# Extra TensorE matmuls in every phase of the attention stage's loop, to keep the array's clock up

A Trainium2 kernel in raw Bass, reviewed for correctness before it was run.

## The reference

~~~python
import numpy as np
import jax
import jax.numpy as jnp
def _softmax(x, axis=-1):
    return jax.nn.softmax(x, axis=axis)
def _gelu(x):
    return jax.nn.gelu(x, approximate=True)
def _silu(x):
    return jax.nn.silu(x)
def _sigmoid(x):
    return jax.nn.sigmoid(x)
def _layernorm(x, axis=-1, eps=1e-05):
    m = jnp.mean(x, axis=axis, keepdims=True)
    v = jnp.var(x, axis=axis, keepdims=True)
    return (x - m) / jnp.sqrt(v + eps)
def _scatter_add(tgt, idx, src, axis=0):
    return tgt.at[idx].add(src)
def _segment_sum(src, seg, n):
    return jax.ops.segment_sum(src, seg, n)
kernel_name = 'mk_gnn_preln_d2_gnn_r16_56b960'
def setup_inputs(seed: int=0):
    np.random.seed(seed)
    _w = jnp.asarray
    def _rec_inputs():
        import jax
        import jax.numpy as jnp
        _gk = jax.random.key(seed)
        x = -0.0003713 + 1 * jax.random.normal(jax.random.fold_in(_gk, 1), (6250, 256), jnp.float32)
        src = jax.random.randint(jax.random.fold_in(_gk, 2), (100000,), 0, 6250, jnp.int32)
        dst = jnp.minimum((6250 * jax.random.uniform(jax.random.fold_in(_gk, 3), (100000,)) ** 2.0).astype(jnp.int32), 99999)
        _o = jnp.argsort(dst, stable=True)
        src = src[_o]
        dst = dst[_o]
        edge_weight1 = jax.random.uniform(jax.random.fold_in(_gk, 13), (100000, 1), jnp.float32, 0.0, 1)
        node_vec1 = jax.random.uniform(jax.random.fold_in(_gk, 14), (6250, 1), jnp.float32, 0.0, 1)
        return (x, src, dst, edge_weight1, node_vec1)
    x, src, dst, edge_weight1, node_vec1 = _rec_inputs()
    def _L0_gnn_setup():
        import jax, jax.numpy as jnp
        import numpy as np
        N_NODES = 3125
        N_EDGES = 50000
        DIM = 256
        HEADS = 8
        DIM_OUT = 32
        key = jax.random.key(seed)
        ks = jax.random.split(key, 9)
        s = 1.0 / np.sqrt(DIM)
        inner = HEADS * DIM_OUT
        return {'x': jax.random.normal(ks[0], (N_NODES, DIM), dtype=jnp.float32), 'Wq': jax.random.uniform(ks[1], (DIM, inner), jnp.float32, -s, s), 'bq': jax.random.uniform(ks[2], (inner,), jnp.float32, -s, s), 'Wk': jax.random.uniform(ks[3], (DIM, inner), jnp.float32, -s, s), 'bk': jax.random.uniform(ks[4], (inner,), jnp.float32, -s, s), 'Wv': jax.random.uniform(ks[5], (DIM, inner), jnp.float32, -s, s), 'bv': jax.random.uniform(ks[6], (inner,), jnp.float32, -s, s), 'src': jax.random.randint(ks[7], (N_EDGES,), 0, N_NODES), 'dst': jax.random.randint(ks[8], (N_EDGES,), 0, N_NODES)}
    _L0_gnn_all = _L0_gnn_setup()
    _L0_gnn_in = {k: v for k, v in _L0_gnn_all.items() if k in ('Wq', 'bq', 'Wk', 'bk', 'Wv', 'bv')}
    del _L0_gnn_all
    def _L1_gnn_setup():
        import jax, jax.numpy as jnp
        import numpy as np
        C = 1.0
        K = 1.0 / C
        SQRTK = K ** 0.5
        EPS = 1e-07
        MIN_NORM = 1e-15
        MAX_NORM = 1000000.0
        NORM_FACTOR = 100.0
        def mink_dot(x, y):
            return -x[..., 0:1] * y[..., 0:1] + jnp.sum(x[..., 1:] * y[..., 1:], axis=-1, keepdims=True)
        def mink_norm(u):
            return jnp.sqrt(jnp.clip(mink_dot(u, u), EPS, None))
        def arcosh(t):
            return jnp.arccosh(jnp.clip(t, 1.0 + EPS, None))
        def proj(x):
            y = x[..., 1:]
            x0 = jnp.sqrt(K + jnp.sum(y * y, axis=-1, keepdims=True))
            return jnp.concatenate([x0, y], axis=-1)
        def proj_tan(u, x):
            ux = jnp.sum(x[..., 1:] * u[..., 1:], axis=-1, keepdims=True)
            u0 = ux / jnp.clip(x[..., 0:1], EPS, None)
            return jnp.concatenate([u0, u[..., 1:]], axis=-1)
        def expmap(u, x):
            normu = jnp.clip(mink_norm(u), None, MAX_NORM)
            theta = jnp.clip(normu / SQRTK, MIN_NORM, None)
            return proj(jnp.cosh(theta) * x + jnp.sinh(theta) * u / theta)
        def sqdist(x, y):
            theta = jnp.clip(-mink_dot(x, y) / K, 1.0 + EPS, None)
            return jnp.clip(K * arcosh(theta) ** 2, None, 50.0)
        def logmap(x, y):
            xy = jnp.clip(mink_dot(x, y) + K, None, -EPS) - K
            u = y + xy * x * C
            normu = jnp.clip(mink_norm(u), MIN_NORM, None)
            dist = jnp.sqrt(sqdist(x, y))
            return proj_tan(dist * u / normu, x)
        def logmap0(x):
            y = x[..., 1:]
            y_norm = jnp.clip(jnp.linalg.norm(y, axis=-1, keepdims=True), MIN_NORM, None)
            theta = jnp.clip(x[..., 0:1] / SQRTK, 1.0 + EPS, None)
            res = SQRTK * arcosh(theta) * y / y_norm
            return jnp.concatenate([jnp.zeros_like(x[..., 0:1]), res], axis=-1)
        def expmap0(u):
            y = u[..., 1:]
            y_norm = jnp.clip(jnp.linalg.norm(y, axis=-1, keepdims=True), MIN_NORM, None)
            theta = y_norm / SQRTK
            return proj(jnp.concatenate([SQRTK * jnp.cosh(theta), SQRTK * jnp.sinh(theta) * y / y_norm], axis=-1))
        N, E, D, EDGE_DIM = (625, 20000, 256, 1)
        key = jax.random.key(seed)
        ks = jax.random.split(key, 12)
        u = jnp.concatenate([jnp.zeros((N, 1), jnp.float32), 0.1 * jax.random.normal(ks[0], (N, D - 1), jnp.float32)], axis=-1)
        x = expmap0(u)
        distances = jax.random.uniform(ks[1], (E, EDGE_DIM), jnp.float32)
        edges = jax.random.randint(ks[2], (2, E), 0, N)
        node_mask = jnp.ones((N, 1), jnp.float32)
        edge_mask = jnp.ones((E, 1), jnp.float32)
        s = 0.02
        return {'x': x, 'distances': distances, 'edges': edges, 'node_mask': node_mask, 'edge_mask': edge_mask, 'att_w1': s * jax.random.normal(ks[3], (2 * D + EDGE_DIM, D), jnp.float32), 'att_b1': jnp.zeros((D,), jnp.float32), 'att_w2': s * jax.random.normal(ks[4], (D, 1), jnp.float32), 'att_b2': jnp.zeros((1,), jnp.float32), 'mlp_w1': s * jax.random.normal(ks[5], (D, D), jnp.float32), 'mlp_b1': jnp.zeros((D,), jnp.float32), 'mlp_w2': s * jax.random.normal(ks[6], (D, D), jnp.float32), 'mlp_b2': jnp.zeros((D,), jnp.float32)}
    _L1_gnn_all = _L1_gnn_setup()
    _L1_gnn_in = {k: v for k, v in _L1_gnn_all.items() if k in ('att_w1', 'att_b1', 'att_w2', 'att_b2', 'mlp_w1', 'mlp_b1', 'mlp_w2', 'mlp_b2')}
    del _L1_gnn_all
    return {'x': x, 'src': src, 'dst': dst, 'edge_weight1': edge_weight1, 'node_vec1': node_vec1, 'L0_gnn_Wq': _L0_gnn_in['Wq'], 'L0_gnn_bq': _L0_gnn_in['bq'], 'L0_gnn_Wk': _L0_gnn_in['Wk'], 'L0_gnn_bk': _L0_gnn_in['bk'], 'L0_gnn_Wv': _L0_gnn_in['Wv'], 'L0_gnn_bv': _L0_gnn_in['bv'], 'L1_gnn_att_w1': _L1_gnn_in['att_w1'], 'L1_gnn_att_b1': _L1_gnn_in['att_b1'], 'L1_gnn_att_w2': _L1_gnn_in['att_w2'], 'L1_gnn_att_b2': _L1_gnn_in['att_b2'], 'L1_gnn_mlp_w1': _L1_gnn_in['mlp_w1'], 'L1_gnn_mlp_b1': _L1_gnn_in['mlp_b1'], 'L1_gnn_mlp_w2': _L1_gnn_in['mlp_w2'], 'L1_gnn_mlp_b2': _L1_gnn_in['mlp_b2']}
def reference(x, src, dst, edge_weight1, node_vec1, L0_gnn_Wq, L0_gnn_bq, L0_gnn_Wk, L0_gnn_bk, L0_gnn_Wv, L0_gnn_bv, L1_gnn_att_w1, L1_gnn_att_b1, L1_gnn_att_w2, L1_gnn_att_b2, L1_gnn_mlp_w1, L1_gnn_mlp_b1, L1_gnn_mlp_w2, L1_gnn_mlp_b2):
    import jax
    import jax.numpy as jnp
    def _L0_gnn_ref(x, Wq, bq, Wk, bk, Wv, bv, src, dst):
        import jax, jax.numpy as jnp
        import numpy as np
        N_NODES = 3125
        N_EDGES = 50000
        DIM = 256
        HEADS = 8
        DIM_OUT = 32
        n = x.shape[0]
        q = (x @ Wq + bq).reshape(n, HEADS, DIM_OUT)
        k = (x @ Wk + bk).reshape(n, HEADS, DIM_OUT)
        v = (x @ Wv + bv).reshape(n, HEADS, DIM_OUT)
        scores = jnp.einsum('ehd,ehd->eh', q[src], k[dst]) / jnp.sqrt(jnp.asarray(DIM_OUT, dtype=x.dtype))
        m = jax.ops.segment_max(scores, dst, num_segments=n)
        m = jnp.where(jnp.isfinite(m), m, 0.0)
        e = jnp.exp(scores - m[dst])
        z = jax.ops.segment_sum(e, dst, num_segments=n)
        p = e / jnp.maximum(z[dst], 1e-16)
        out = jax.ops.segment_sum(v[src] * p[:, :, None], dst, num_segments=n)
        return out.reshape(n, HEADS * DIM_OUT)
    def _L1_gnn_ref(x, distances, edges, node_mask, edge_mask, att_w1, att_b1, att_w2, att_b2, mlp_w1, mlp_b1, mlp_w2, mlp_b2):
        import jax, jax.numpy as jnp
        import numpy as np
        C = 1.0
        K = 1.0 / C
        SQRTK = K ** 0.5
        EPS = 1e-07
        MIN_NORM = 1e-15
        MAX_NORM = 1000000.0
        NORM_FACTOR = 100.0
        def mink_dot(x, y):
            return -x[..., 0:1] * y[..., 0:1] + jnp.sum(x[..., 1:] * y[..., 1:], axis=-1, keepdims=True)
        def mink_norm(u):
            return jnp.sqrt(jnp.clip(mink_dot(u, u), EPS, None))
        def arcosh(t):
            return jnp.arccosh(jnp.clip(t, 1.0 + EPS, None))
        def proj(x):
            y = x[..., 1:]
            x0 = jnp.sqrt(K + jnp.sum(y * y, axis=-1, keepdims=True))
            return jnp.concatenate([x0, y], axis=-1)
        def proj_tan(u, x):
            ux = jnp.sum(x[..., 1:] * u[..., 1:], axis=-1, keepdims=True)
            u0 = ux / jnp.clip(x[..., 0:1], EPS, None)
            return jnp.concatenate([u0, u[..., 1:]], axis=-1)
        def expmap(u, x):
            normu = jnp.clip(mink_norm(u), None, MAX_NORM)
            theta = jnp.clip(normu / SQRTK, MIN_NORM, None)
            return proj(jnp.cosh(theta) * x + jnp.sinh(theta) * u / theta)
        def sqdist(x, y):
            theta = jnp.clip(-mink_dot(x, y) / K, 1.0 + EPS, None)
            return jnp.clip(K * arcosh(theta) ** 2, None, 50.0)
        def logmap(x, y):
            xy = jnp.clip(mink_dot(x, y) + K, None, -EPS) - K
            u = y + xy * x * C
            normu = jnp.clip(mink_norm(u), MIN_NORM, None)
            dist = jnp.sqrt(sqdist(x, y))
            return proj_tan(dist * u / normu, x)
        def logmap0(x):
            y = x[..., 1:]
            y_norm = jnp.clip(jnp.linalg.norm(y, axis=-1, keepdims=True), MIN_NORM, None)
            theta = jnp.clip(x[..., 0:1] / SQRTK, 1.0 + EPS, None)
            res = SQRTK * arcosh(theta) * y / y_norm
            return jnp.concatenate([jnp.zeros_like(x[..., 0:1]), res], axis=-1)
        def expmap0(u):
            y = u[..., 1:]
            y_norm = jnp.clip(jnp.linalg.norm(y, axis=-1, keepdims=True), MIN_NORM, None)
            theta = y_norm / SQRTK
            return proj(jnp.concatenate([SQRTK * jnp.cosh(theta), SQRTK * jnp.sinh(theta) * y / y_norm], axis=-1))
        row, col = (edges[0], edges[1])
        N = x.shape[0]
        x_tangent = logmap0(x)
        x_local_tangent = logmap(x[row], x[col])
        x_local_self_tangent = logmap(x, x)
        cat = jnp.concatenate([x_tangent[row], x_tangent[col], distances], axis=-1)
        h = jax.nn.silu(cat @ att_w1 + att_b1)
        att = jax.nn.sigmoid(h @ att_w2 + att_b2) * edge_mask
        agg = jax.ops.segment_sum(x_local_tangent * att, row, num_segments=N) / NORM_FACTOR
        mlp_out = jax.nn.silu(agg @ mlp_w1 + mlp_b1) @ mlp_w2 + mlp_b2
        out = x_local_self_tangent + mlp_out
        support_t = proj_tan(out, x)
        return expmap(support_t, x)
    edge_index = jnp.stack([src, dst])
    h = jnp.maximum(_layernorm(x, axis=-1), 0.0)
    x = x + _L0_gnn_ref(h, L0_gnn_Wq, L0_gnn_bq, L0_gnn_Wk, L0_gnn_bk, L0_gnn_Wv, L0_gnn_bv, src, dst)
    h = jnp.maximum(_layernorm(x, axis=-1), 0.0)
    x = x + _L1_gnn_ref(h, edge_weight1, edge_index, node_vec1, edge_weight1, L1_gnn_att_w1, L1_gnn_att_b1, L1_gnn_att_w2, L1_gnn_att_b2, L1_gnn_mlp_w1, L1_gnn_mlp_b1, L1_gnn_mlp_w2, L1_gnn_mlp_b2)
    return x
_drawn_inputs = setup_inputs
def setup_inputs(seed=0):
    import zlib
    import numpy as np
    out = dict(_drawn_inputs(seed))
    spreads = {'L1_gnn_att_b1': (0.0, 0.8), 'L1_gnn_mlp_b1': (0.0, 0.1), 'L1_gnn_mlp_b2': (0.0, 0.1)}
    factors = {'L0_gnn_bq': 8.0, 'L1_gnn_att_w1': 8.0, 'L1_gnn_att_w2': 8.0}
    for name, (base, spread) in spreads.items():
        noise = np.random.default_rng([zlib.crc32(name.encode()), seed]).standard_normal(out[name].shape)
        drawn = base * np.exp(spread * noise) if base else spread * noise
        out[name] = jnp.asarray(drawn.astype(out[name].dtype))
    for name, factor in factors.items():
        out[name] = (out[name] * factor).astype(out[name].dtype)
    return out
~~~

## The kernel before

This version passed the check below.

Parts that the change does not touch are left out, as marked.

~~~python
import itertools
import math
from contextlib import ExitStack
import concourse.bass as bass
from concourse import mybir
F32 = mybir.dt.float32
BF16 = mybir.dt.bfloat16
I32 = mybir.dt.int32
I16 = mybir.dt.int16
ALU = mybir.AluOpType
ACT = mybir.ActivationFunctionType
AX = mybir.AxisListType
P = 128
NODES, DIM, HEADS = 6250, 256, 8
DH = DIM // HEADS
EDGES = 100000
SPAN = 2
ROWS = P - 1
STRIPES = (slice(0, P - 16), slice(P - 16, ROWS))
NB = -(-NODES // ROWS)
NP_ = NB * ROWS
ET = -(-EDGES // (SPAN * P)) * SPAN
PAD_NODE = NP_ - 1
STEPS = -(-(ET + NB - 1) // 16) * 16
SCOL = -(-STEPS // P)
SP_ = SCOL * P
HD = DH + 1
AW = HEADS * HD
TW = DIM + 1
BIG = 1e30
NOWHERE = 65536.0
EPS = 1e-7
FAR = 50.0
SCORE = 1.0 / math.sqrt(DH)
G = 8
# ... lines 36 to 45 left out
class Stage(ExitStack):
# ... lines 47 to 49 left out
    def sem(self, name):
        handle = self.enter_context(self.nc.semaphore(f"{self.tag}_{name}"))
        self.sems.append(handle)
        return handle
    def gather_sem(self, m, name):
        return m.ctx.enter_context(self.nc.semaphore(f"{self.tag}_{name}"))
# ... lines 56 to 67 left out
def consts(nc, m):
    with Stage(nc, "consts") as ctx:
        sem = ctx.sem
        pool_done, load_done = sem("const_pool"), sem("const_load")
        with nc.Block() as block:
            @block.gpsimd
            def _(pool):
                ln = Links(pool, pool_done)
                ln.mark(nc.gpsimd.iota(m.ramp[:, :], pattern=[[1, P]], base=0, channel_multiplier=0,
                                       allow_small_or_imprecise_dtypes=True))
                ln.mark(nc.gpsimd.iota(m.lane[:, :], pattern=[[0, 1]], base=0, channel_multiplier=1,
                                       allow_small_or_imprecise_dtypes=True))
                ln.mark(nc.gpsimd.iota(m.step_no[:, :], pattern=[[P, SCOL]], base=0, channel_multiplier=1,
                                       allow_small_or_imprecise_dtypes=True))
                ln.mark(nc.gpsimd.memset(m.ones[:, :], 1.0))
                ln.mark(nc.gpsimd.memset(m.minus[:, :], -1.0))
                ln.mark(nc.gpsimd.iota(m.minus_lane[:, :], pattern=[[0, 1]], base=0, channel_multiplier=-1,
                                       allow_small_or_imprecise_dtypes=True))
                ln.mark(nc.gpsimd.memset(m.ident[:, :], 0.0))
                ln.wait()
                pool.sem_inc(m.nothing, 1)
# ... lines 89 to 92 left out
                ln.wait()
                ln.mark(nc.gpsimd.affine_select(out=m.ident[:, :], in_=m.ident[:, :], compare_op=ALU.not_equal, fill=1.0,
                                                base=0, pattern=[[-1, P]], channel_multiplier=1))
                ln.wait()
RT = -(-ET // P)
FULL = ET // P
WORD = 13
TOP = 1 << 17
LOW, HIGH = 7, 17
LEVELS = range(LOW + 1, HIGH + 1)
WIDE = 1 << (HIGH - LOW)
N_SUB = LOW * (LOW + 1) // 2 + sum(level for level in LEVELS)
PART = (1 << 16) // ROWS
# ... lines 106 to 131 left out
PEN = P + 4
def steps_cols(span):
    return -(-(ET // span + NB - 1) // P)
PRE, FIRST_SLOT = 12, G * 2 * DIM
PRE_GROUPS = -(-PRE // G)
RB = 10
ROUNDS = NB // RB
assert ROUNDS * RB == NB
class Products:
    HALF = RB // 2
    STATS = ((0, 4), (4, 8), (8, 12), (12, 16), (16, 20), (20, 20), (20, 23), (23, 26), (26, 28), (28, 30))
    UNITS = 7
    def __init__(self, nc, m, ctx):
        sb = lambda n, s, d=F32: ctx.enter_context(nc.sbuf_tensor(f"qkv_{n}", s, d))
        pb = lambda n, s: ctx.enter_context(nc.psum_tensor(f"qkv_{n}", s, F32))
# ... lines 147 to 226 left out
    def vector(self, dve, g):
        V = self.nc.vector
# ... lines 229 to 232 left out
    def turn(self, pe, n):
# ... lines 234 to 237 left out
        for c in range(2):
            last = self.nc.tensor.transpose(self.pt[:, n % 2, c * P:(c + 1) * P], self.x[:, g % 2, b, c * P:(c + 1) * P], self.m.ident[:, :])
        last.then_inc(self.turned, 1)
    def product(self, bank, n, w):
        TE = self.nc.tensor
        TE.matmul(bank, self.ones3[:, :], self.bias3[:, w * DIM:(w + 1) * DIM], start=True, stop=False)
        for c in range(2):
            last = TE.matmul(bank, self.hT[:, n % 4, c, :], self.wts[:, w, c, :], start=False, stop=(c == 1))
        return last
    def tensor(self, pe, count):
# ... lines 248 to 302 left out
    def scalar(self, act, count):
        A = self.nc.scalar
# ... lines 305 to 325 left out
class Order:
    def __init__(self, nc, m, ctx, tag, key_in, other_in, weighed, e):
        sb = lambda n, s, d: ctx.enter_context(nc.sbuf_tensor(f"{tag}_{n}", s, d))
# ... lines 329 to 331 left out
        SC = steps_cols(SPAN)
# ... lines 333 to 351 left out
DST_COLS, DST_ROWS = (0, 0, 1, 1, 1, 1, 1, 1, 1, 1), 1
SRC_FIRST, SRC_COLS, SRC_ROWS = (1, 6), (0, 0, 0, 0, 0, 1, 1, 1, 1, 1), 2
ACT_FIRST = (1, 1, 1, 1, 1, 0, 2, 2, 2, 1, 0, 0, 2, 3, 2, 2, 3, 2, 2, 3, 2, 2, 3, 2, 2, 3, 2, 2)
ACT_ROWS = (2, 2, 1, 2, 3, 2, 0)
ACT_COLS_FULL = (2, 2, 2, 1, 0, 2)
FINISH_AT = {1: 1, 2: 2, 5: 3, 7: 4, 9: 5}
def sort_both(nc, m, by_dst, by_src):
    with Stage(nc, "sorts") as ctx:
        sb = lambda n, s, d: ctx.enter_context(nc.sbuf_tensor(f"sort_{n}", s, d))
        pb = lambda n, s: ctx.enter_context(nc.psum_tensor(f"sort_{n}", s, F32))
        sem = ctx.sem
        guest = Products(nc, m, ctx)
        D = Order(nc, m, ctx, "by_dst", m.in_dst, m.in_src, False, by_dst)
        S = Order(nc, m, ctx, "by_src", m.in_src, m.in_dst, True, by_src)
        SC, N = steps_cols(SPAN), steps_cols(SPAN) * P * SPAN * P
# ... lines 367 to 384 left out
        END = N_SUB % 2
        FIRST = LOW * (LOW + 1) // 2
        HALVES = ((0, 4), (4, RT))
# ... lines 388 to 392 left out
        with nc.Block() as block:
            @block.sync
            def _(sp):
# ... lines 396 to 438 left out
                for n, first in enumerate((P - 1, P + SPAN * P)):
                    ends = D.e.marks[0:1, first:first + N].rearrange("o (j s x) -> s (o j) x", s=P, x=SPAN * P)
                    sp.dma_start(D.edge[:, n, :], ends[:, :, 0], allow_slow_non_contiguous=True).then_inc(D.edge_in, 16)
                store_cols(D)
                sp.wait_ge(D.penned, 1)
# ... lines 444 to 463 left out
            def _(dve):
                V = nc.vector
# ... lines 466 to 492 left out
                def network(o, between):
# ... lines 494 to 537 left out
                    for level in range(1, LOW + 1):
                        in_rows(1 << level, True)
                        for q in range(level - 1, 0, -1):
                            in_rows(1 << q, False)
# ... lines 542 to 579 left out
                def finish(o, step):
# ... lines 581 to 583 left out
                    if step == 0:
# ... lines 585 to 588 left out
                        sm.do(V.scalar_tensor_tensor(stp[:, 5, :], blk_i[:, :], 0.0, stp[:, 4, :], ALU.add, ALU.add))
                        sm.tt(spread[:, :, :], m.ident[:, :].unsqueeze(1).to_broadcast([P, RT, P]), bcast(stp[:, 5, :], P), ALU.mult)
                        dve.sem_inc(o.ready, 1)
                    elif step == 1:
# ... lines 593 to 643 left out
                    else:
# ... lines 645 to 647 left out
                        NE = ALU.not_equal
# ... lines 649 to 688 left out
            def _(pe):
                T = nc.tensor
                def turn(o, n):
# ... lines 692 to 696 left out
                    for half, (u, v) in enumerate(HALVES):
                        if not o.weighed:
                            pe.wait_ge(o.dv, halves_done[n][half])
                        for j in range(u, v):
                            last = T.transpose(pk[:, half, (j - u) * P:(j - u + 1) * P], (kr if to_cols else kc)[a][:, j * P:(j + 1) * P], m.ident[:, :])
                        last.then_inc(o.k_turned, 1)
                    if o.weighed:
                        pe.wait_ge(o.wv, 2 * done)
                        for half, (u, v) in enumerate(HALVES):
                            for j in range(u, v):
                                last = T.transpose(pw[:, half, (j - u) * P:(j - u + 1) * P], (wr if to_cols else wc)[a][:, j * P:(j + 1) * P], m.ident[:, :])
                            last.then_inc(o.w_turned, 1)
                def sums(o):
                    pe.wait_ge(o.ready, 1)
                    for j in range(RT):
                        last = T.matmul(ps[:, j // 4, (j % 4) * P:(j % 4 + 1) * P], m.ones[:, :], spread[:, j, :], start=True, stop=True)
                    last.then_inc(o.summed, 1)
                def offsets(o):
                    pe.wait_ge(o.placed, 1)
                    T.transpose(ps[0:SC, 0, 0:P], o.stp[:, 3, 0:SC], m.ident[:, :])
                    T.transpose(ps[0:SC, 0, P:2 * P], o.stp[:, 1, 0:SC], m.ident[:, :]).then_inc(o.summed, 1)
                def turn_parts(o, to, rows_of):
                    for i in range(SPAN):
                        spot = place(to, SPAN, i, SC)
                        for j in range(SC):
                            last = T.transpose(spot[:, j * P:(j + 1) * P], rows_of(j, i), m.ident[:, :])
                        last.then_inc(o.turned, 1)
                def all_parts(o):
# ... lines 725 to 748 left out
            def _(act):
                A = nc.scalar
# ... lines 751 to 846 left out
def mid_stage(nc, m):
    with Stage(nc, "mid") as ctx:
        sb = lambda n, s, d=F32: ctx.enter_context(nc.sbuf_tensor(f"mid_{n}", s, d))
        pb = lambda n, s: ctx.enter_context(nc.psum_tensor(f"mid_{n}", s, F32))
        sem = ctx.sem
        HALF = RB // 2
# ... lines 853 to 874 left out
        NEGM, VAR, ROOT, RSTD, SHIFT = range(5)
        L_ = lambda g, j: ln_st[:, g % 2, j, :]
        STEPS_ = ROUNDS + 2
        with nc.Block() as block:
# ... lines 879 to 912 left out
            def _(dve):
                V = nc.vector
# ... lines 915 to 917 left out
                S_ = lambda j: st[:, j, :]
# ... lines 919 to 966 left out
                Z_, A_, R_, LN, Q_, QQ, SER, X_ = (S_(j) for j in range(9, 17))
# ... lines 968 to 1044 left out
            def _(act):
                A = nc.scalar
                S_ = lambda j: st[:, j, :]
# ... lines 1048 to 1122 left out
            def _(pe):
                T = nc.tensor
                pe.wait_ge(w_in, 48)
                pe.wait_ge(cleared, 1)
                def turn(n):
# ... lines 1128 to 1131 left out
                    for c in range(2):
                        last = T.transpose(pt[:, n % 2, c * P:(c + 1) * P], hm[:, g % 2, b, c * P:(c + 1) * P], m.ident[:, :])
                    last.then_inc(turned, 1)
                turn(0)
# ... lines 1136 to 1147 left out
def fin_stage(nc, m):
    with Stage(nc, "fin") as ctx:
        sb = lambda n, s, d=F32: ctx.enter_context(nc.sbuf_tensor(f"fin_{n}", s, d))
        pb = lambda n, s: ctx.enter_context(nc.psum_tensor(f"fin_{n}", s, F32))
        sem = ctx.sem
        HALF = RB // 2
# ... lines 1154 to 1179 left out
        LATE = 11
        SLOTS = NB + LATE + 8
# ... lines 1182 to 1187 left out
        with nc.Block() as block:
# ... lines 1189 to 1223 left out
            def _(dve):
                V = nc.vector
                ln = Links(dve, dv)
                sm = Small(dve, V, ln)
                S_ = lambda j: st[:, j, :]
# ... lines 1229 to 1358 left out
            def _(act):
                A = nc.scalar
                S_ = lambda j: st[:, j, :]
# ... lines 1362 to 1430 left out
            def _(pe):
                T = nc.tensor
                pe.wait_ge(made, 4)
                pe.wait_ge(bias_in, 16)
                def turn(n, rows, pt_half, turned, evac):
                    if n >= 2:
                        pe.wait_ge(evac, n - 1)
                    for c in range(2):
                        last = T.transpose(pt[:, 2 * pt_half + n % 2, c * P:(c + 1) * P], rows[:, c * P:(c + 1) * P], m.ident[:, :])
                    last.then_inc(turned, 1)
                def project(n, bank, hT_, layer, proj):
                    T.matmul(bank, ones3[:, :], bias[:, layer * DIM:(layer + 1) * DIM], start=True, stop=False)
                    for c in range(2):
                        last = T.matmul(bank, hT_[:, n % 4, c, :], wts[:, layer, c, :], start=False, stop=(c == 1))
# ... lines 1445 to 1476 left out
SUPER = ET // SPAN + NB - 1
SG = G // SPAN
WSTEPS = P // HEADS
WG = WSTEPS // G
WINDOWS = SUPER * SPAN // WSTEPS
AGROUPS = WINDOWS * WG
RING = 5
LAG = WG + 1
BODY = RING * WG
AROUNDS = AGROUPS // BODY
# ... lines 1487 to 1516 left out
def attention(nc, m, edges):
    with Stage(nc, "at") as ctx:
        sb = lambda n, s, d=F32: ctx.enter_context(nc.sbuf_tensor(f"at_{n}", s, d))
        pb = lambda n, s: ctx.enter_context(nc.psum_tensor(f"at_{n}", s, F32))
        sem = ctx.sem
        SLOT = G * 2 * DIM
# ... lines 1523 to 1526 left out
        COLS = BODY
# ... lines 1528 to 1546 left out
        out = pb("out", [P, 2, 512])
        pT = pb("pT", [P, 512])
        ps = pb("ps", [P, 512])
        bc_in = [sem(f"bc_in{h}") for h in range(2)]
# ... lines 1551 to 1561 left out
            w = t.plus(-WG)
            return w if w.exists() else None
        with nc.Block() as block:
            @block.sync
            def _(sp):
                def fetch_col(t):
                    if not t.exists() or t.static and t.n < PRE_GROUPS:
                        return
                    if t.plus(-COLS).exists():
                        sp.wait_ge(hot_in, t.plus(-COLS).n + 1)
                        sp.wait_ge(weighed, 2 * t.plus(-COLS).n + 2)
                    sp.dma_start(col[:, t.h, :, :], edges.cols[:, bass.ds(t.n * G, G), :]).then_inc(col_in[t.h], 16)
                def fetch_marks(t):
                    if t.plus(-2).exists():
                        sp.wait_ge(kx_in, t.plus(-2).n * SG + SG)
                    sp.dma_start(hotT[:, t.h % 2, :], edges.lk[:, bass.ds(t.n * (G * P), G * P)].to_broadcast([P, G * P])).then_inc(bc_in[t.h % 2], 16)
                def fetch(t):
                    fetch_col(t.plus(PRE_GROUPS + 1))
                    if not t.static or t.n:
                        fetch_marks(t)
                    if t.h % WG == 0:
                        if t.plus(-BODY).exists():
                            sp.wait_ge(readied, t.plus(-BODY).window * 3 + 3)
                        sp.dma_start(pens[:, t.wslot, :],
                                     edges.pens[bass.ds(t.window * WSTEPS, WSTEPS), :].unsqueeze(1).to_broadcast([WSTEPS, HEADS, PEN])).then_inc(pen_in[t.wslot], 16)
                        sp.dma_start(breaks[:, t.wslot, :, :],
                                     edges.pens[bass.ds(t.window * WSTEPS, WSTEPS), P + 1:P + 3].unsqueeze(0).to_broadcast([HEADS, WSTEPS, 2])).then_inc(pen_in[t.wslot], 16)
                fetch_marks(Turn(0, 0))
                sp.dma_start(off[:, :], edges.off[0:1, 0:SUPER]).then_inc(c_in, 16)
                sp.dma_start(blk[:, :], edges.blk[0:1, 0:1 + SUPER].to_broadcast([P, 1 + SUPER])).then_inc(c_in, 16)
                fetch_col(Turn(0, PRE_GROUPS))
                each_turn(sp, fetch, 0)
            @block.gpsimd
            def _(pool):
                def gather_rows(t):
                    done = max(0, PRE - t.n * G) if t.static else 0
                    if done >= G:
                        return
                    if t.static and t.n == 3:
                        pool.wait_ge(m.late_near, 16)
                        pool.wait_ge(m.late_lines, 16 * (4 + steps_cols(SPAN)))
                    pool.wait_ge(col_in[t.h], (t.i + 1) * 16)
                    pool.sem_inc(m.nothing, 1)
                    for k in range(done, G):
                        if k % (G // 2) == 0 and t.plus(-RING).exists():
                            pool.wait_ge(weighed, 2 * t.plus(-RING).n + 1 + k // (G // 2))
                            pool.sem_inc(m.nothing, 1)
                        pool.indirect_dma_start(out=ring[t.slot][:, k, :], out_offset=None, in_=m.d_qv,
                                                in_offset=bass.IndirectOffsetOnAxis(ap=col[:, t.h, k, 0:1], axis=0)).then_inc(got[t.slot], 16)
                each_turn(pool, gather_rows, 0)
            @block.tensor
            def _(pe):
                TE = nc.tensor
                pe.wait_ge(c_in, 32)
                pe.wait_ge(made, 7)
                starts = Starts(pe, "at_pe", off, (NB - 1) * AW, 2)
                def near(t, p):
                    if not t.exists():
                        return
                    if p % 2 == 0:
                        starts.fetch(t.n * SG + p, 2)
                    at = starts.values(p % 2, 1)[0]
                    if p == 0:
                        pe.wait_ge(hotT_in, t.n + 1)
                    before = t.plus(-1)
                    if before.exists():
                        pe.wait_ge(mixed, before.n * SG + p + 1)
                    for k in range(SPAN):
                        last = TE.matmul(kx[:, p, k * DIM:(k + 1) * DIM], hotT[:, t.h % 2, (SPAN * p + k) * P:(SPAN * p + k + 1) * P],
                                         m.keys[:, bass.ds(at, DIM)], start=True, stop=True)
                    last.then_inc(kx_in, 1)
                def sums(t, p):
                    if not t.exists():
                        return
                    if p == 0:
                        pe.wait_ge(hot_in, t.n + 1)
                        pe.wait_ge(z_in, t.n + 1)
                    if p % 2 == 0:
                        pe.wait_ge(weighed, 2 * t.n + p // 2 + 1)
                    if p >= 2:
                        pe.wait_ge(summed, t.n * SG + p - 1)
                    elif t.plus(-1).exists():
                        pe.wait_ge(summed, t.plus(-1).n * SG + p + 3)
                    for k in range(SPAN):
                        j = SPAN * p + k
                        last = TE.matmul(out[:, p % 2, 0:AW], hot[:, t.h % 2, j, :], pv[:, t.h % 2, j].rearrange("p h d -> p (h d)"),
                                         start=(k == 0), stop=(k == SPAN - 1))
                    last.then_inc(out_in, 1)
                def chain(t, w, p):
                    n = w.window
                    if p == 0:
                        pe.wait_ge(scored, 2 * t.n)
                        if w.plus(-WG).exists():
                            pe.wait_ge(cleared, n)
                        TE.transpose(pT[:, 0:P], sc.rearrange("p k h -> p (k h)"), m.ident[:, :]).then_inc(t1_in, 1)
                    if p == 1:
                        pe.wait_ge(ended, n + 1)
                        if w.plus(-WG).exists():
                            pe.wait_ge(fac_in, n)
                        TE.matmul(ps[0:HEADS, 0:2 * WSTEPS], sel[:, :], ends.rearrange("p v k -> p (v k)"), start=True, stop=True).then_inc(m1_in, 1)
                    if p == 2:
                        pe.wait_ge(carried, 2 * n + 2)
                        both = carry[:, 0:2 * (WSTEPS + 2)].rearrange("h (v k) -> h v k", v=2)[:, :, 0:WSTEPS]
                        TE.matmul(ps[:, 4 * WSTEPS:6 * WSTEPS].rearrange("p (v k) -> p v k", v=2), selT.rearrange("h k g -> h (k g)"), both,
                                  start=True, stop=True).then_inc(m2_in, 1)
                    if p == 3:
                        pe.wait_ge(cleared, n + 1)
                        TE.transpose(ps[:, P:2 * P], shifted[:, :], m.ident[:, :]).then_inc(t2_in, 1)
                        pe.wait_ge(readied, 3 * n + 3)
                        TE.matmul(ps[:, 2 * P:2 * P + HEADS], first[:, :], scale[:, :], start=True, stop=True).then_inc(m3_in, 1)
                def period(t):
                    w = window_of(t)
                    old = t.plus(-LAG - 1)
                    for p in range(SG):
                        sums(old, p)
                        near(t if p < 2 else t.plus(1), (p + 2) % SG)
                        if w:
                            chain(t, w, p)
                near(Turn(0, 0), 0)
                near(Turn(0, 0), 1)
                each_turn(pe, period, LAG + 1)
            @block.scalar
            def _(act):
                A = nc.scalar
                one = m.ones[:, 0:1]
                def hot_columns(t):
                    if not t.exists():
                        return
                    act.wait_ge(bc_in[t.h % 2], t.turns(2) * 16)
                    A.activation(hotT[:, t.h % 2, :], hotT[:, t.h % 2, :], ACT.Abs, bias=m.minus_lane[:, 0:1]).then_inc(far_cols, 1)
                    act.wait_ge(far_cols, t.n + 1)
                    A.activation(hotT[:, t.h % 2, :], hotT[:, t.h % 2, :], ACT.Relu, scale=-1.0, bias=one).then_inc(hotT_in, 1)
                def hot_rows(t):
                    if not t.exists():
                        return
                    act.wait_ge(col_in[t.h], (t.i + 1) * 16)
                    if t.plus(-2).exists():
                        act.wait_ge(out_in, t.plus(-2).n * SG + SG)
                    for k in range(G):
                        A.activation(hot[:, t.h % 2, k, :], m.ramp[:, :], ACT.Abs, scale=-1.0,
                                     bias=col[:, t.h, k, 1:2].bitcast(F32)).then_inc(far_rows, 1)
                    act.wait_ge(far_rows, t.n * G + G)
                    A.activation(hot[:, t.h % 2], hot[:, t.h % 2], ACT.Relu, scale=-1.0, bias=one).then_inc(hot_in, 1)
                def weights(w):
                    n = w.window
                    act.wait_ge(m3_in, n + 1)
                    act.wait_ge(t2_in, n + 1)
                    if w.plus(-BODY).exists():
                        act.wait_ge(weighed, 2 * (w.plus(-BODY).n + WG))
                    A.activation(pw[:, w.wslot].rearrange("p k h -> p (k h)"), ps[:, P:2 * P], ACT.Exp, scale=SCORE).then_inc(p_in, 1)
                    if w.plus(-WG).exists():
                        act.wait_ge(summed, w.plus(-WG).n * SG + 1)
                    A.activation(fac[:, :], ps[:, 2 * P:2 * P + HEADS], ACT.Exp, scale=SCORE).then_inc(fac_in, 1)
                def weight_sums(t):
                    if not t.exists():
                        return
                    act.wait_ge(p_in, t.window + 1)
                    k0 = (t.h % WG) * G
                    A.copy(pv[:, t.h % 2, :, :, DH], pw[:, t.wslot, k0:k0 + G, :]).then_inc(z_in, 1)
                def period(t):
                    hot_columns(t.plus(1))
                    hot_rows(t.plus(-LAG))
                    weight_sums(t.plus(-LAG))
                    w = window_of(t)
                    if w:
                        weights(w)
                hot_columns(Turn(0, 0))
                each_turn(act, period, LAG + 1)
            @block.vector
            def _(dve):
                V = nc.vector
                halves = m.ident[:, :].rearrange("p (k h) -> p k h", h=HEADS)
                V.tensor_reduce(pick[:, :], halves, axis=AX.X, op=ALU.add).then_inc(made, 1)
                V.tensor_reduce(sel[:, :], halves.rearrange("p k h -> p h k"), axis=AX.X, op=ALU.add).then_inc(made, 1)
                V.tensor_copy(selT[:, :, :], m.ident[0:HEADS, 0:HEADS].unsqueeze(1).to_broadcast([HEADS, WSTEPS, HEADS])).then_inc(made, 1)
                V.memset(carry[:, :], -BIG).then_inc(made, 1)
                V.memset(m.area[:, 0:DIM], 0.0).then_inc(made, 1)
                V.memset(m.area.rearrange("p (b a) -> p b a", a=AW)[:, :, DIM:AW], 0.0).then_inc(made, 1)
                dve.wait_ge(c_in, 32)
                V.tensor_tensor(keep[:, :], blk[:, 1:1 + SUPER], blk[:, 0:SUPER], ALU.is_equal).then_inc(made, 1)
                dve.wait_ge(made, 7)
                starts = Starts(dve, "at_dve", off, (NB - 1) * AW, SG)
                HEAD0, TAIL0 = 0, WSTEPS + 2
                def weigh(t, half):
                    if not t.exists():
                        return
                    if half == 0:
                        dve.wait_ge(p_in, t.window + 1)
                        if t.plus(-2).exists():
                            dve.wait_ge(out_in, t.plus(-2).n * SG + SG)
                    k = slice(half * (G // 2), (half + 1) * (G // 2))
                    k0 = (t.h % WG) * G + half * (G // 2)
                    V.tensor_tensor(pv[:, t.h % 2, k, :, 0:DH], ring[t.slot][:, k, DIM:2 * DIM].rearrange("p k (h d) -> p k h d", d=DH),
                                    pw[:, t.wslot, k0:k0 + G // 2, :].unsqueeze(3).to_broadcast([P, G // 2, HEADS, DH]), ALU.mult).then_inc(weighed, 1)
                def rescale(t, at):
                    dve.wait_ge(fac_in, t.window + 1)
                    block_at = m.acc_l0[:, bass.ds(at, AW)].rearrange("p (h d) -> p h d", d=HD)
                    if t.plus(-1).exists():
                        dve.wait_ge(summed, t.n * SG)
                    V.tensor_tensor(block_at, block_at, bcast(fac[:, :], HD), ALU.mult).then_inc(rescaled, 1)
                    dve.wait_ge(rescaled, t.window + 1)
                def mult(t, p):
                    if not t.exists():
                        return
                    if p == 0:
                        dve.wait_ge(got[t.slot], t.turns(RING) * (16 * G))
                    if p % 2 == 0 and t.plus(-1).exists():
                        dve.wait_ge(scored, 2 * t.n - 1 + p // 2)
                    dve.wait_ge(kx_in, t.n * SG + p + 1)
                    V.tensor_tensor(prod[:, SPAN * p:SPAN * p + SPAN, :], ring[t.slot][:, SPAN * p:SPAN * p + SPAN, 0:DIM],
                                    kx[:, p, :].rearrange("p (a d) -> p a d", a=SPAN), ALU.mult).then_inc(mixed, 1)
                def score(t, half):
                    if not t.exists():
                        return
                    k = slice(half * (G // 2), (half + 1) * (G // 2))
                    k0 = (t.h % WG) * G + half * (G // 2)
                    dve.wait_ge(mixed, t.n * SG + (half + 1) * (SG // 2))
                    if t.h % WG == 0 and half == 0 and t.plus(-1).exists():
                        dve.wait_ge(t1_in, t.window)
                    V.tensor_reduce(sc[:, k0:k0 + G // 2, :].rearrange("p k h -> p (k h)"), prod[:, k, :].rearrange("p k (h d) -> p (k h) d", d=DH),
                                    axis=AX.X, op=ALU.add).then_inc(scored, 1)
                def add(t, p, at):
                    if not t.exists():
                        return
                    dve.wait_ge(out_in, t.n * SG + p + 1)
                    row = m.acc_l0[:, bass.ds(at[p], AW)]
                    if p or t.plus(-1).exists():
                        dve.wait_ge(summed, t.n * SG + p)
                    V.scalar_tensor_tensor(row, row, keep[:, bass.ds(t.n * SG + p, 1)], out[:, p % 2, 0:AW], ALU.mult, ALU.add).then_inc(summed, 1)
                def runs_alone(w):
# ... lines 1792 to 1794 left out
                    dve.wait_ge(t1_in, n + 1)
                    V.tensor_tensor_scan(runs[:, 0, :], pen[:, 0:P], pT[:, 0:P], -BIG, ALU.add, ALU.max).then_inc(ran, 1)
                    V.tensor_tensor_scan(runs[:, 1, ::-1], pen[:, 1:P + 1][:, ::-1], pT[:, 0:P][:, ::-1], -BIG, ALU.add, ALU.max).then_inc(ran, 1)
                    dve.wait_ge(ran, 4 * n + 2)
                    V.tensor_tensor(ends[:, :, :], pick[:, :].unsqueeze(1).to_broadcast([P, 2, WSTEPS]),
# ... lines 1800 to 1808 left out
                def maxima(w):
# ... lines 1810 to 1816 left out
                    dve.wait_ge(came_in, 2 * n + 1)
                    V.tensor_tensor_scan(runs[:, 0, :], pen[:, 0:P], pT[:, 0:P], came[:, 0:1], ALU.add, ALU.max).then_inc(ran, 1)
                    dve.wait_ge(came_in, 2 * n + 2)
                    V.tensor_tensor_scan(runs[:, 1, ::-1], pen[:, 1:P + 1][:, ::-1], pT[:, 0:P][:, ::-1], came[:, 1:2], ALU.add, ALU.max).then_inc(ran, 1)
                    dve.wait_ge(ran, 4 * n + 4)
                    V.tensor_tensor(top[:, :], runs[:, 0, :], runs[:, 1, :], ALU.max).then_inc(topped, 1)
                    dve.wait_ge(topped, n + 1)
                    V.tensor_tensor(shifted[:, :], pT[:, 0:P], top[:, :], ALU.subtract).then_inc(cleared, 1)
                    V.scalar_tensor_tensor(drop[:, :], carry[:, HEAD0:HEAD0 + 1], pen[0:HEADS, 0:1], top[0:HEADS, 0:1], ALU.add, ALU.subtract).then_inc(readied, 1)
                    dve.wait_ge(readied, 3 * n + 2)
                    V.tensor_scalar(scale[:, :], m.ident[0:HEADS, 0:HEADS], drop[:, 0:1], None, ALU.mult).then_inc(readied, 1)
                    V.tensor_copy(carry[:, HEAD0:HEAD0 + 1], carry[:, HEAD0 + WSTEPS:HEAD0 + WSTEPS + 1]).then_inc(taken, 1)
                def period(t):
# ... lines 1830 to 1855 left out
XB = DIM + 2
XW = XB + DIM
def messages(nc, m, edges):
    with Stage(nc, "ms") as ctx:
        sb = lambda n, s, d=F32: ctx.enter_context(nc.sbuf_tensor(f"ms_{n}", s, d))
        pb = lambda n, s: ctx.enter_context(nc.psum_tensor(f"ms_{n}", s, F32))
        sem = ctx.sem
        PAIRS, DSLOT, LATE = 10, G * TW, WG + 2
# ... lines 1864 to 1872 left out
        WSLOTS = BODY // WG
# ... lines 1874 to 1878 left out
        SQ, AL, FARM = (given[:, v] for v in range(3))
        DD, Q, E, A, R, ROOT, U, NN, EX, Z, LN, S, OWN = (work[:, v, :] for v in range(13))
        T, DEN, FLAG = Q, DD, U
# ... lines 1882 to 1915 left out
        with nc.Block() as block:
# ... lines 1917 to 1949 left out
            def _(pool):
                GP = nc.gpsimd
                PER = 10
# ... lines 1953 to 2022 left out
            def _(pe):
                TE = nc.tensor
                pe.wait_ge(c_in, 80)
                starts = Starts(pe, "ms_pe", off, (NB - 1) * TW, 2)
                def near(t, p):
# ... lines 2028 to 2044 left out
                    for k in range(SPAN):
                        rows = hotT[:, t.h % 2, (SPAN * p + k) * P:(SPAN * p + k + 1) * P]
                        TE.matmul(near_a[:, (SPAN * p + k) % 4, 0:TW], rows, m.tab_a[:, bass.ds(at, TW)], start=True, stop=True)
                        last = TE.matmul(near_c[:, p % 2, k * DIM:(k + 1) * DIM], rows, m.tab_c[:, bass.ds(at, DIM)], start=True, stop=p % 2 == 0)
                        if p % 2:
                            last = TE.matmul(near_c[:, p % 2, k * DIM:(k + 1) * DIM], m.ident[:, :], far_rows(t, p)[:, k, XB:XW],
                                             start=False, stop=True)
                    last.then_inc(near_in, 1)
                def sums(t, p):
# ... lines 2054 to 2061 left out
                    for k in range(SPAN):
                        j = SPAN * p + k
                        last = TE.matmul(out[:, p % 2, 0:TW], hot[:, j, :], dd[t.slot][:, j, 0:TW], start=(k == 0), stop=(k == SPAN - 1))
                    last.then_inc(out_in, 1)
                def period(t):
# ... lines 2067 to 2074 left out
            def _(act):
                AC = nc.scalar
# ... lines 2077 to 2131 left out
            def _(dve):
                V = nc.vector
                PER = 13
# ... lines 2135 to 2252 left out
_INS = ["x", "src", "dst", "edge_weight1", "L0_gnn_Wq", "L0_gnn_bq", "L0_gnn_Wk", "L0_gnn_bk", "L0_gnn_Wv", "L0_gnn_bv",
        "L1_gnn_att_w1", "L1_gnn_att_b1", "L1_gnn_att_w2", "L1_gnn_att_b2", "L1_gnn_mlp_w1", "L1_gnn_mlp_b1",
        "L1_gnn_mlp_w2", "L1_gnn_mlp_b2"]
_OUTS = [((NODES, DIM), "float32")]
def program(nc, ins, out):
# ... lines 2258 to 2261 left out
    with ExitStack() as ctx:
        sb = lambda n, s, d=F32: ctx.enter_context(nc.sbuf_tensor(n, s, d))
        m.ctx = ctx
        dr = lambda n, s, d=F32: nc.dram_tensor(n, s, d).ap()
        m.ramp, m.lane = sb("ramp", [P, P]), sb("lane", [P, 1])
        m.step_no = sb("step_no", [P, SCOL])
        m.minus, m.minus_lane = sb("minus", [P, 1]), sb("minus_lane", [P, 1])
        m.ones, m.ident, m.neg_ln2 = sb("ones", [P, P]), sb("ident", [P, P]), sb("neg_ln2", [P, 1])
        m.nothing = ctx.enter_context(nc.semaphore("nothing"))
        m.d_qv, m.d_x1, m.d_xr = dr("d_qv", (NP_, 2 * DIM)), dr("d_x1", (NP_, DIM)), dr("d_xr", (NP_, XW))
        m.d_bias = dr("d_bias", (3, 3 * DIM), BF16)
        TAB, AREA = NB * TW, (NB + 1) * AW
# ... lines 2274 to 2278 left out
        m.at_col_in = [ctx.enter_context(nc.semaphore(f"at_col_in{h}")) for h in range(BODY)]
        m.at_got = [ctx.enter_context(nc.semaphore(f"at_got{h}")) for h in range(RING)]
        m.late_lines, m.late_near = ctx.enter_context(nc.semaphore("late_lines")), ctx.enter_context(nc.semaphore("late_near"))
        m.low = sb("low", [P, TW + TAB])
        by_dst, by_src = Mem(), Mem()
        with ExitStack() as early:
            sb_early = lambda n, s, d=F32: early.enter_context(nc.sbuf_tensor(n, s, d))
            SC = steps_cols(SPAN)
# ... lines 2287 to 2292 left out
            consts(nc, m)
            for tag, e, weighed, span, stride in (("by_dst", by_dst, False, SPAN, AW), ("by_src", by_src, True, SPAN, TW)):
                W, steps = 2 if weighed else 1, steps_cols(span) * P
                e.stride = stride
# ... lines 2297 to 2313 left out
def kernel(**inputs):
# ... lines 2315 to 2320 left out
    for name in _INS:
# ... lines 2322 to 2329 left out
        args.append(nc.dram_tensor(f"in_{name}_dram", a.shape, _mybir.dt.from_np(a.dtype), kind="ExternalInput").ap())
    outs = []
    for i, (shape, dtype) in enumerate(_OUTS):
        dt = _mybir.dt.from_np(_np.dtype(dtype))
        outs.append(nc.dram_tensor(f"out_{i}_dram", shape, dt, kind="ExternalOutput").ap())
# ... lines 2335 to 2338 left out
~~~

## The change

The attention stage's TensorE stream often pauses for VectorE, and the array falls back to its slower clock during those pauses. The change adds `stay_warm`, which issues two 128×128 identity matmuls at the end of each of the four phases of a period. Their results go to columns 128 to 383 of `pT`, which nothing reads, so the arithmetic of the kernel stays as it was. No waits or increments are added.

~~~diff
--- before.py
+++ after.py
@@ -1668,16 +1668,20 @@
                         pe.wait_ge(cleared, n + 1)
                         TE.transpose(ps[:, P:2 * P], shifted[:, :], m.ident[:, :]).then_inc(t2_in, 1)
                         pe.wait_ge(readied, 3 * n + 3)
                         TE.matmul(ps[:, 2 * P:2 * P + HEADS], first[:, :], scale[:, :], start=True, stop=True).then_inc(m3_in, 1)
+                def stay_warm():
+                    for n in range(2):
+                        TE.matmul(pT[:, (1 + n) * P:(2 + n) * P], m.ident[:, :], m.ident[:, :], start=True, stop=True)
                 def period(t):
                     w = window_of(t)
                     old = t.plus(-LAG - 1)
                     for p in range(SG):
                         sums(old, p)
                         near(t if p < 2 else t.plus(1), (p + 2) % SG)
                         if w:
                             chain(t, w, p)
+                        stay_warm()
                 near(Turn(0, 0), 0)
                 near(Turn(0, 0), 1)
                 each_turn(pe, period, LAG + 1)
             @block.scalar
~~~

## The check

The check is the build for the chip, then a run in the instruction-level simulator with its race detector on. The run must end, and the outputs must be finite and agree with the reference within bounds. The ways it can end:

A. it passes
B. a data race: two accesses to the same memory (SBUF, PSUM or DRAM) that nothing orders, a PSUM bank conflict among them
C. a semaphore race: a wait that different increments can meet, or an increment or clear that is not ordered with a wait and can change what the wait sees
D. deadlock or hang: instructions wait on each other for ever, whether the build finds the cycle, the simulator stops, or the run times out
E. NaN or inf turns up in an output or on the way
F. wrong values: finite, but they differ from the reference by more than the check allows
G. a read of memory that was never written or still holds another tile's data, or an access out of bounds
H. the build refuses the kernel: no space, an operand or instruction that the hardware rules do not allow, or a check of the builder such as low-precision accumulation
I. the chip stops the program with an error

## The review, before the run

**PSUM budget.** `kx` is indexed by four `p` of 512 fp32 columns, which makes four banks. `out = pb("out", [P, 2, 512])` takes two, and `pT` and `ps` take one each. All eight banks are in use, so the filler cannot have a bank of its own. It writes `pT[:, (1 + n) * P:(2 + n) * P]`, columns 128–383. `pT` is `[P, 512]` fp32, exactly one 2 KiB bank, so these writes share bank and all four quadrants with `pT[:, 0:P]`.

**Who reads that bank.** VectorE reads `pT[:, 0:P]` in the two scans of `runs_alone`, the two scans of `maxima`, and the subtract into `shifted`. The Trainium skill's PSUM page says that TensorE writing and VectorE reading one bank × quadrant at once is a collision, even at disjoint columns. Ordering is therefore needed per bank, not per byte.

**Ordering, phase by phase, window n.**
- p=0: `TE.transpose(pT[:, 0:P], ...)` increments `t1_in`, then `stay_warm` issues two matmuls with no wait. VectorE is released by `dve.wait_ge(t1_in, n + 1)` and starts its first scan. PE next waits for VectorE's pT work at `pe.wait_ge(ended, n + 1)`, in p=1, after this filler. Nothing orders the p=0 filler with the `runs_alone` scans.
- p=1: the filler comes after `ended`, so it follows those scans. It precedes the p=2 matmul that increments `m2_in`, on which the `maxima` input depends. This phase looks ordered.
- p=2: the filler is issued right after `m2_in`. `maxima` then scans `pT` twice and runs `V.tensor_tensor(shifted[:, :], pT[:, 0:P], ...)`. PE waits for `cleared` only in p=3. This filler is unordered with three reads.
- p=3: it follows `pe.wait_ge(cleared, n + 1)`, so it is safe.

The pattern repeats for all 55 windows (SUPER 440, × 2 / 16). The first affected period is the first in which `window_of` returns a window.

**The old code ordered this by bank.** The old schedule wrote `pT` once per window, behind `cleared`. In `ps`, ScalarE waits for `m3_in` before reading the columns of `t2_in`. PE also waits for `fac_in` before writing `ps[0:HEADS, 0:2 * WSTEPS]`, although ScalarE reads other columns. The filler leaves out that care.

**Checked and found safe**
- Bytes: columns 128–383 of `pT` have no reader in the code shown, so no value changes.
- Accumulate bits: `start=True` clears the whole bank's bits, but `pT` holds only one-shot transposes. The open groups are in `out`, in other banks.
- Semaphores: the filler neither waits nor increments, so all counts hold and no new wait cycle can form.
- Operands: `m.ident` is written in `consts` and only read here. It is fp32 [128,128], and N=128 fits within one bank.
- WAW among fillers and with the next transpose: one engine, and matmuls complete in program order.
- Numerics: identity times identity is finite, with nothing left unwritten.
- Volume: 8 matmuls a period over about 114 periods is roughly 900, too few for a time limit.
- Stage end: the last filler increments nothing, so it relies on the block's closing synchronisation. This is a lesser doubt.

**Least trusted place:** the `stay_warm()` call after p=0 and p=2, against the VectorE reads of `pT[:, 0:P]`. A pass would need a detector that compares only bytes. At p=0 the filler runs just as VectorE is released.

Chances: A 13%, B 80%, C 1%, D 1%, E 1%, F 1%, G 1%, H 1%, I 1%.

Forecast: B

## The result

The version failed with a data race.

~~~text
PsumBankConflict: PSUM bank conflict (core 0): DVE READ(at_pT) and the earlier PE WRITE(at_pT) both use PSUM bank 6, partitions 0-31, and nothing orders them: the earlier instruction is PE instruction #1069 and engine DVE is only synchronized with PE instructions through #1067. Two engines may not access one 2048-byte PSUM bank within the same 32-partition quadrant at the same time, reads included and whether or not their bytes overlap (here partitions 0-127 on PE and 0-127 on DVE): the bank is one single-ported RAM per partition and the hardware does not arbitrate. On trn2 the NEFF runs to completion and NRT reports TRAINIUM_NC_ERROR_TYPE_PSUM_COLLISION (NRT_EXEC_COMPLETED_WITH_ERR, code 1004), a colliding read can return corrupted data and a colliding Activation or DVE write is mostly dropped; measured for every pairing of a PE write, an Activation read or write and a DVE read or write in one block, clean across quadrants and across banks. Order the two with a semaphore wait, or put them on different banks. (neuron-cc's scheduler fences such pairs, in a pass concourse does not run; Tile serializes the accesses to each PSUM bank.)
Prior Instruction I-8911 :  PE Matmult out=[dt.float32@at_pT_set+256:[[512, 128], [1, 128]]] in=[dt.float32@ident_set:[[128, 128], [1, 128]], dt.float32@ident_set:[[128, 128], [1, 128]]] start_tensor_calc=True stop_tensor_calc=True tile_size=(128, 128) tile_position=(0, 0) 
Current Instruction I-19609 : DVE TensorScalarPtr wait:S[at_t1_in]>=1 out=[dt.float32@at_runs_set:[[256, 128], [1, 128]]] in=[dt.float32@at_pens_set:[[660, 128], [1, 128]], -1000000000000000000000000000000, dt.float32@at_pT_set:[[512, 128], [1, 128]]] op0=AluOpType.add reverse0=False op1=AluOpType.max reverse1=False apply_transpose=False is_tensor_scalar_addr=False is_scalar_tensor_tensor=True is_tensor_tensor_scan=True negate_second_output=False  update:S[at_ran]++1
~~~

## The repair

A later version passed the same check. Against the failing version:

~~~diff
--- before.py
+++ after.py
@@ -1621,18 +1621,20 @@
                     if p % 2 == 0:
                         starts.fetch(t.n * SG + p, 2)
                     at = starts.values(p % 2, 1)[0]
                     if p == 0:
                         pe.wait_ge(hotT_in, t.n + 1)
                     before = t.plus(-1)
                     if before.exists():
                         pe.wait_ge(mixed, before.n * SG + p + 1)
                     for k in range(SPAN):
+                        TE.matmul(kx[:, p, k * DIM:k * DIM + P], m.ident[:, :], m.ident[:, :], start=True, stop=True)
+                    for k in range(SPAN):
                         last = TE.matmul(kx[:, p, k * DIM:(k + 1) * DIM], hotT[:, t.h % 2, (SPAN * p + k) * P:(SPAN * p + k + 1) * P],
                                          m.keys[:, bass.ds(at, DIM)], start=True, stop=True)
                     last.then_inc(kx_in, 1)
                 def sums(t, p):
                     if not t.exists():
                         return
                     if p == 0:
                         pe.wait_ge(hot_in, t.n + 1)
                         pe.wait_ge(z_in, t.n + 1)
@@ -1663,30 +1665,26 @@
                         pe.wait_ge(carried, 2 * n + 2)
                         both = carry[:, 0:2 * (WSTEPS + 2)].rearrange("h (v k) -> h v k", v=2)[:, :, 0:WSTEPS]
                         TE.matmul(ps[:, 4 * WSTEPS:6 * WSTEPS].rearrange("p (v k) -> p v k", v=2), selT.rearrange("h k g -> h (k g)"), both,
                                   start=True, stop=True).then_inc(m2_in, 1)
                     if p == 3:
                         pe.wait_ge(cleared, n + 1)
                         TE.transpose(ps[:, P:2 * P], shifted[:, :], m.ident[:, :]).then_inc(t2_in, 1)
                         pe.wait_ge(readied, 3 * n + 3)
                         TE.matmul(ps[:, 2 * P:2 * P + HEADS], first[:, :], scale[:, :], start=True, stop=True).then_inc(m3_in, 1)
-                def stay_warm():
-                    for n in range(2):
-                        TE.matmul(pT[:, (1 + n) * P:(2 + n) * P], m.ident[:, :], m.ident[:, :], start=True, stop=True)
                 def period(t):
                     w = window_of(t)
                     old = t.plus(-LAG - 1)
                     for p in range(SG):
                         sums(old, p)
                         near(t if p < 2 else t.plus(1), (p + 2) % SG)
                         if w:
                             chain(t, w, p)
-                        stay_warm()
                 near(Turn(0, 0), 0)
                 near(Turn(0, 0), 1)
                 each_turn(pe, period, LAG + 1)
             @block.scalar
             def _(act):
                 A = nc.scalar
                 one = m.ones[:, 0:1]
                 def hot_columns(t):
                     if not t.exists():
~~~

## Which parts matter

Each of these was run through the same check:

- only the part of the repair at lines 1630 to 1630 (from `last = TE.matmul(kx[:, p, k * DIM:(k + 1) * DIM], hotT[:, t.h % 2, (SP`) of the failing version: failed with a data race, as before
- only the part of the repair at lines 1683 to 1683 (from `stay_warm()`) of the failing version: passed the check

## Why

**The fault.** `pT` is `[P, 512]` fp32, which is exactly one 2048-byte bank; the tool calls it bank 6. Before the change, PE wrote that bank once per window, in phase 0 of `chain`, and VectorE read it afterwards. The transpose's increment `then_inc(t1_in, 1)` released the readers, and `pe.wait_ge(cleared, n)` held back the next transpose. With one writer instruction, that handshake covered the whole bank.

The change adds more writers of the same bank. `stay_warm()` is called after every phase and issues `TE.matmul(pT[:, (1 + n) * P:(2 + n) * P], ...)` twice, with no wait before it and no increment after it. In phase 0 of a period that has a window, PE's order is:
1. `TE.transpose(pT[:, 0:P], ...)`, which increments `t1_in`.
2. The filler with n=0, at columns 128–255.
3. The filler with n=1, at columns 256–383.

VectorE passes `dve.wait_ge(t1_in, n + 1)` once step 1 completes, then runs the first scan of `runs_alone` over `pT[:, 0:P]`. Steps 2 and 3 come after the increment, so VectorE knows nothing of them.

**The message matches.** The earlier write is at `at_pT_set+256`, which is `(1 + n) * P` with n=1. The reader waits on `S[at_t1_in]>=1`, so it belongs to window 0. Its output starts at the head of `at_runs_set` and its initial value is -1e30, so it is the forward scan `runs[:, 0, :]` of `runs_alone`. PE instruction #1069 against "only synchronized with PE instructions through #1067" fits the transpose as #1067 and the fillers as #1068 and #1069. The columns are disjoint, but the tool checks bank and quadrant, "whether or not their bytes overlap".

Fillers issued before the first transpose do no harm. They precede it in PE's order, and the wait on `t1_in` covers them.

**The repair.** The runs of parts decide. Removing only the call `stay_warm()` passed. Adding only the new filler in `near`, with the call left in, failed as before. Dropping the call is therefore the whole cure, and a real one: no unordered write to the `pT` bank remains. Removing the `def stay_warm()` lines only clears away an unused function.

The new filler in `near` has nothing to do with curing the race. It keeps the purpose of the change in a place that is already ordered. It writes `kx[:, p, ...]` after `pe.wait_ge(mixed, before.n * SG + p + 1)`, so the bank's previous reader is done. It comes before the matmul that carries `last.then_inc(kx_in, 1)`, so the next reader waits for it too. The real products, with `start=True`, then overwrite its columns.

**Not settled.** The message names one conflict. The phase 2 filler also looks unordered in the lines shown: it follows the `m2_in` matmul, while `maxima` reads `pT` three times and PE waits for `cleared` only in phase 3. The order of VectorE's work within a period is left out, however, and a wait there on a later `out_in` or `kx_in` could cover this filler. No run above shows that conflict. The increment of `ended` and the wait on `m2_in`, which together would order the phase 1 filler with the reads before and after it, lie in lines left out. No timing is shown, so whether either filler raises the clock is open.

## On a chip

It would probably do harm: the Trainium skill's PSUM page reports that a TensorE write and a VectorE read that overlap in time on one bank and quadrant, even at disjoint columns, raise `PSUM_COLLISION` (status 1004), and that colliding readers mostly get wrong data, with a smaller share of wrong elements where the read covers less than a bank. Here those reads feed the softmax maxima. Whether the two accesses meet in time in this kernel is not shown by any run on a chip.

## The review in hindsight

The forecast was right. The deciding step was to count PSUM first: `kx` four banks, `out` two, `pT` and `ps` one each. That left the filler no bank of its own and showed that in `pT` it shares one with the VectorE scans. The review then asked for ordering per bank and not per byte, and walked the four phases.

Its sentence on phase 0, that "Nothing orders the p=0 filler with the `runs_alone` scans", names the very pair in the tool's message. It also saw that the harm comes from issuing the filler after the instruction that carries `t1_in`. Its phase 2 finding fits the lines shown, but it rests on a VectorE order that is left out, and no run shows it. No real flaw appears in the steps that carried the forecast.

## What to carry to other kernels

When a change adds a write to an unused part of a PSUM tensor, list every other engine that uses the same 2 KiB bank and quadrant, because disjoint columns do not keep engines apart. On TensorE, whose matmuls complete in program order, an increment covers the matmul that carries it and the matmuls before it but none after it, so a write added just after a signalling instruction is unordered with the reader it releases unless some other wait orders the two. A place to look for is between an existing wait for the bank's last reader and the existing instruction that signals the next one, as the repaired version uses in `near`; check there too that the bank holds no open accumulation group and that nothing still needed is overwritten.
